# A change to a kernel

A Trainium2 kernel in Tile for eight cores. Each change is traced through the code before it is run; then its result is given, and at the end why.

## The reference

~~~python
import numpy as np
import jax
import jax.numpy as jnp
def _softmax(x, axis=-1):
    return jax.nn.softmax(x, axis=axis)
def _gelu(x):
    return jax.nn.gelu(x, approximate=True)
def _silu(x):
    return jax.nn.silu(x)
def _sigmoid(x):
    return jax.nn.sigmoid(x)
def _layernorm(x, axis=-1, eps=1e-5):
    m = jnp.mean(x, axis=axis, keepdims=True)
    v = jnp.var(x, axis=axis, keepdims=True)
    return (x - m) / jnp.sqrt(v + eps)
def _scatter_add(tgt, idx, src, axis=0):
    return tgt.at[idx].add(src)
def _segment_sum(src, seg, n):
    return jax.ops.segment_sum(src, seg, n)
kernel_name = 'mk_conv_seq_d2_conv_nchw16_375fdd'
def setup_float32(seed: int = 0):
    np.random.seed(seed)
    _w = jnp.asarray
    def _rec_inputs():
        import jax
        import jax.numpy as jnp
        _gk = jax.random.key(0)
        x = -0.000125 + 0.9999 * jax.random.normal(jax.random.fold_in(_gk, 1), (32, 16, 256, 256), jnp.float32)
        return x
    x = _rec_inputs()
    def _L0_conv_setup():
        import jax, jax.numpy as jnp
        import numpy as np
        C = 16
        HID = 128
        B, H, W = (32, 256, 256)
        key = jax.random.key(0)
        ks = jax.random.split(key, 6)
        x = jax.random.normal(ks[0], (B, C, H, W), dtype=jnp.float32)
        conv_w = jax.random.normal(ks[1], (C, C, 3, 3), dtype=jnp.float32) * (1.0 / np.sqrt(C * 9))
        w1 = jax.random.normal(ks[2], (HID, C), dtype=jnp.float32) * (1.0 / np.sqrt(C))
        b1 = jax.random.normal(ks[3], (HID,), dtype=jnp.float32) * 0.01
        w2 = jax.random.normal(ks[4], (C, HID), dtype=jnp.float32) * (1.0 / np.sqrt(HID))
        b2 = jax.random.normal(ks[5], (C,), dtype=jnp.float32) * 0.01
        return {'x': x, 'conv_w': conv_w, 'w1': w1, 'b1': b1, 'w2': w2, 'b2': b2}
    _L0_conv_all = _L0_conv_setup()
    _L0_conv_in = {k: v for k, v in _L0_conv_all.items() if k in ('conv_w', 'w1', 'b1', 'w2', 'b2', )}
    del _L0_conv_all
    def _L1_conv_setup():
        import jax, jax.numpy as jnp
        import numpy as np
        def _conv2d_same(x, w, b):
            y = jax.lax.conv_general_dilated(x, w, window_strides=(1, 1), padding=((1, 1), (1, 1)), dimension_numbers=('NCHW', 'OIHW', 'NCHW'))
            return y + b[None, :, None, None]
        key = jax.random.key(0)
        ks = jax.random.split(key, 5)
        B, C, H, W = (16, 16, 512, 512)
        K = 3
        bound = float(np.sqrt(1.0 / (C * K * K)))
        x = jax.random.normal(ks[0], (B, C, H, W), dtype=jnp.float32)
        w1 = jax.random.uniform(ks[1], (C, C, K, K), minval=-bound, maxval=bound, dtype=jnp.float32)
        b1 = jax.random.uniform(ks[2], (C,), minval=-bound, maxval=bound, dtype=jnp.float32)
        w2 = jax.random.uniform(ks[3], (C, C, K, K), minval=-bound, maxval=bound, dtype=jnp.float32)
        b2 = jax.random.uniform(ks[4], (C,), minval=-bound, maxval=bound, dtype=jnp.float32)
        return {'x': x, 'w1': w1, 'b1': b1, 'w2': w2, 'b2': b2}
    _L1_conv_all = _L1_conv_setup()
    _L1_conv_in = {k: v for k, v in _L1_conv_all.items() if k in ('w1', 'b1', 'w2', 'b2', )}
    del _L1_conv_all
    return {
        "x": x,
        "L0_conv_conv_w": _L0_conv_in["conv_w"],
        "L0_conv_w1": _L0_conv_in["w1"],
        "L0_conv_b1": _L0_conv_in["b1"],
        "L0_conv_w2": _L0_conv_in["w2"],
        "L0_conv_b2": _L0_conv_in["b2"],
        "L1_conv_w1": _L1_conv_in["w1"],
        "L1_conv_b1": _L1_conv_in["b1"],
        "L1_conv_w2": _L1_conv_in["w2"],
        "L1_conv_b2": _L1_conv_in["b2"],
    }
def reference_float32(x, L0_conv_conv_w, L0_conv_w1, L0_conv_b1, L0_conv_w2, L0_conv_b2, L1_conv_w1, L1_conv_b1, L1_conv_w2, L1_conv_b2):
    import jax
    import jax.numpy as jnp
    def _L0_conv_ref(x, conv_w, w1, b1, w2, b2):
        import jax, jax.numpy as jnp
        import numpy as np
        C = 16
        HID = 128
        B, H, W = (32, 256, 256)
        y = jax.lax.conv_general_dilated(x, conv_w, window_strides=(1, 1), padding=((1, 1), (1, 1)), dimension_numbers=('NCHW', 'OIHW', 'NCHW'))
        h = jax.nn.relu(jnp.einsum('bchw,kc->bkhw', y, w1) + b1[None, :, None, None])
        upd = jnp.einsum('bkhw,ck->bchw', h, w2) + b2[None, :, None, None]
        return x + upd
    def _L1_conv_ref(x, w1, b1, w2, b2):
        import jax, jax.numpy as jnp
        import numpy as np
        def _conv2d_same(x, w, b):
            y = jax.lax.conv_general_dilated(x, w, window_strides=(1, 1), padding=((1, 1), (1, 1)), dimension_numbers=('NCHW', 'OIHW', 'NCHW'))
            return y + b[None, :, None, None]
        out = _conv2d_same(x, w1, b1)
        out = jax.nn.relu(out)
        out = _conv2d_same(out, w2, b2)
        return out + x
    def _gn(v, G=8, eps=1e-5):
        B_, C_, H_, W_ = v.shape
        g = v.reshape(B_, G, C_ // G, H_, W_)
        m = jnp.mean(g, axis=(2, 3, 4), keepdims=True)
        s = jnp.var(g, axis=(2, 3, 4), keepdims=True)
        return ((g - m) / jnp.sqrt(s + eps)).reshape(v.shape)
    def _ln_c(v, eps=1e-6):
        m = jnp.mean(v, axis=1, keepdims=True)
        s = jnp.var(v, axis=1, keepdims=True)
        return (v - m) / jnp.sqrt(s + eps)
    def _ln_t(v, eps=1e-5):
        m = jnp.mean(v, axis=-1, keepdims=True)
        s = jnp.var(v, axis=-1, keepdims=True)
        return (v - m) / jnp.sqrt(s + eps)
    def _to_tokens(v):
        B_, C_, H_, W_ = v.shape
        return v.reshape(B_, C_, H_ * W_).transpose(0, 2, 1)
    def _from_tokens(t, like):
        B_, C_, H_, W_ = like.shape
        return t.transpose(0, 2, 1).reshape(B_, C_, H_, W_)
    x = _L0_conv_ref(x, L0_conv_conv_w, L0_conv_w1, L0_conv_b1, L0_conv_w2, L0_conv_b2)
    x = _L1_conv_ref(x, L1_conv_w1, L1_conv_b1, L1_conv_w2, L1_conv_b2)
    return x
_drawn_inputs = setup_float32
def setup_float32(seed=0):
    import zlib
    import numpy as np
    out = dict(_drawn_inputs(seed))
    spreads = {}
    factors = {'L0_conv_b1': 8.0, 'L0_conv_b2': 7.696, 'L1_conv_b1': 4.333}
    for name, (base, spread) in spreads.items():
        noise = np.random.default_rng([zlib.crc32(name.encode()), seed]).standard_normal(out[name].shape)
        drawn = base * np.exp(spread * noise) if base else spread * noise
        out[name] = jnp.asarray(drawn.astype(out[name].dtype))
    for name, factor in factors.items():
        out[name] = (out[name] * factor).astype(out[name].dtype)
    return out
def setup_inputs():
    return {k: jnp.asarray(v).astype(jnp.bfloat16) for k, v in setup_float32(0).items()}
def reference(**inputs):
    out = reference_float32(**{k: v.astype(jnp.float32) for k, v in inputs.items()})
    return jax.tree.map(lambda v: v.astype(jnp.bfloat16), out)
~~~

## The kernel

This version passes the check below.

~~~python
import ml_dtypes
import numpy as np
import concourse.bass as bass
from concourse import mybir
from concourse.libnrt import PhysicalAddress, get_dma_mask_from_physical, logical_to_physical_core_id
BF = mybir.dt.bfloat16
F32 = mybir.dt.float32
ET = mybir.EngineType
ACTF = mybir.ActivationFunctionType
ALU = mybir.AluOpType
NB = 32
ROT = (0, 2)
L1, L2 = 2, 4
BPT = (2, 1, 1)
DIRECT = {(1, 30)} | {(2, b) for b in range(26, NB)}
C1 = {}
C2 = {29: (25, 26), 30: (27,), 31: (28,), 32: (29, 30, 31)}
STORE = {31: (30, 31)}
PUSH = {30: (), 31: (30, 31)}
RT = (5, 8, 5)
HT = (3, 6, 5)
W, FT, LB = 4, 6, 1
def input_shard_spec():
    return {"x": (("core_a", "core_b", "hbm"), None, None, None)}
def grp(s, k):
    return (k + ROT[s]) % 4
def pos(s, r):
    return 32 * grp(s, r // 2) + 16 * (r % 2)
def row_at(s, o):
    return 2 * ((o // 2 - ROT[s]) % 4) + o % 2
def kernel(tc, ins, outs):
    nc = tc.nc
    x, out = ins["x"], outs[0]
    bf = ml_dtypes.bfloat16
    sel = np.zeros((48, 2, 8, 128), np.float32)
    for s in range(2):
        for ci in range(16):
            for o in range(8):
                for kh in range(3):
                    ri = row_at(s, o) + kh - 1
                    if 0 <= ri < 8:
                        sel[kh * 16 + ci, s, o, pos(s, ri) + ci] = 1
    sel_d = nc.inline_tensor(sel.astype(bf), name="sel_c")
    edge = np.zeros((48, 2, 2, 128), np.float32)
    for s in range(2):
        for half, r in ((0, 7), (1, 0)):
            for ci in range(16):
                edge[32 * half + ci, s, half, pos(s, r) + ci] = 1
    edge_d = nc.inline_tensor(edge.astype(bf), name="edge_c")
    idn_d = nc.inline_tensor(np.eye(128, dtype=np.float32).astype(bf), name="idn_c")
    rep_d = nc.inline_tensor(np.tile(np.eye(16, dtype=np.float32), (1, 8)).astype(bf), name="rep_c")
    stage = [nc.dram_tensor(f"stage{b}", [2, 2, 16, 8, 256], BF) for b in range(NB)]
    with (
        tc.tile_pool(name="const", bufs=1) as cpool,
        tc.tile_pool(name="work", bufs=1) as wp,
        tc.tile_pool(name="ps", bufs=1, space=bass.MemoryType.PSUM) as pp,
    ):
        convs = [ins["L0_conv_conv_w"], ins["L1_conv_w1"], ins["L1_conv_w2"]]
        cn = cpool.tile([16, 3, 144], BF, name="cn")
        idn = cpool.tile([128, 128], BF, name="idn")
        selt = cpool.tile([48, 2, 8, 128], BF, name="selt")
        edget = cpool.tile([48, 2, 2, 128], BF, name="edget")
        rep = cpool.tile([16, 128], BF, name="rep")
        w1n = cpool.tile([128, 16], BF, name="w1n")
        w2n = cpool.tile([16, 128], BF, name="w2n")
        b1n = cpool.tile([128, 1], BF, name="b1n")
        bn = cpool.tile([16, 3], BF, name="bn")
        def ring(nm, q, p, n):
            return [
                [cpool.tile([p, BPT[q], 2, 258], BF, name=f"{nm}{q}{s}_{i}") for i in range(n)] for s in range(2)
            ]
        RG = [ring("r", q, 128, RT[q]) for q in range(3)]
        hr = [ring("h", q, 96, HT[q]) for q in range(3)]
        xr, x1r, cr = RG
        def at(q, s, b):
            return RG[q][s][(b // BPT[q]) % RT[q]][:, b % BPT[q]]
        def load_x(s, b, engs):
            t = at(0, s, b)
            k = 0
            for im in range(2):
                src = x[2 * s + im, :, 8 * b : 8 * b + 8, :].rearrange("c r w -> r c w")
                d = t[:, im, 1:257]
                parts = [(d, src)] if s == 0 else [(d[64:128], src[0:4]), (d[0:64], src[4:8])]
                for o, i in parts:
                    engs[k % len(engs)].dma_start(out=o, in_=i)
                    k += 1
        def halo(q, j, eng, strips=(0, 1)):
            for s in strips:
                srct = RG[q][s][j % RT[q]]
                dstt = hr[q][s][j % HT[q]]
                m = 516 * BPT[q] - 2
                for half, r in ((0, 7), (1, 0)):
                    p = pos(s, r)
                    a = srct[p : p + 16].rearrange("p n i w -> p (n i w)")
                    st = a.ap[0][0]
                    v = bass.AP(a.tensor, a.offset, [[st, 16], [1, 3], [1, m]])
                    d = dstt[48 * half : 48 * half + 48].rearrange("p n i w -> p (n i w)")[:, 0:m]
                    eng.dma_start(out=d, in_=v)
        def pads(t, eng):
            eng.memset(t[:, :, :, 0:1], 0.0)
            eng.memset(t[:, :, :, 257:258], 0.0)
        warm0 = cpool.tile([128, 512], BF, name="warm0")
        with tc.manual_schedule(engines={ET.PE, ET.Activation, ET.DVE, ET.SP, ET.Pool}):
            nc.vector.memset(warm0[:], 0.0)
            nc.sync.dma_start(out=cn[:, 0], in_=convs[0][:].rearrange("o i h w -> o (i h w)"))
            nc.gpsimd.dma_start(out=selt[:], in_=sel_d[:])
            nc.scalar.dma_start(out=idn[:], in_=idn_d[:])
            for s in range(2):
                pads(xr[s][0], nc.vector)
            for b in range(2):
                load_x(0, b, [nc.sync])
            load_x(1, 0, [nc.gpsimd])
            load_x(1, 1, [nc.scalar])
            nc.sync.dma_start(out=w1n[:], in_=ins["L0_conv_w1"][:])
            nc.sync.dma_start(out=b1n[:], in_=ins["L0_conv_b1"][:].rearrange("(p o) -> p o", o=1))
            for q in (1, 2):
                nc.scalar.dma_start(out=cn[:, q], in_=convs[q][:].rearrange("o i h w -> o (i h w)"))
            for t in xr[0][1:] + xr[1][1:]:
                pads(t, nc.vector)
            halo(0, 0, nc.sync)
            nc.gpsimd.dma_start(out=w2n[:], in_=ins["L0_conv_w2"][:])
            nc.gpsimd.dma_start(out=rep[:], in_=rep_d[:])
            for q, nm in enumerate(("L0_conv_b2", "L1_conv_b1", "L1_conv_b2")):
                nc.gpsimd.dma_start(out=bn[:, q : q + 1], in_=ins[nm][:].rearrange("(p o) -> p o", o=1))
            load_x(0, 2, [nc.sync])
            load_x(1, 2, [nc.gpsimd])
            load_x(0, 3, [nc.sync])
            load_x(1, 3, [nc.gpsimd])
            for b in (4, 5):
                load_x(0, b, [nc.sync])
                load_x(1, b, [nc.gpsimd])
            nc.gpsimd.dma_start(out=edget[:], in_=edge_d[:])
            halo(0, 1, nc.sync)
            for t in cr[0] + cr[1]:
                pads(t, nc.gpsimd)
        WM, WH, WT, WD = [None] * 3, [None] * 3, [None] * 3, [None] * 3
        def prep_direct(q):
            pw = pp.tile([128, 512], F32, tag="cv", bufs=4, name="pw")
            wd = cpool.tile([128, 2, 2, 3, 32], BF, name=f"wd{q}")
            nc.gpsimd.memset(wd[:], 0.0)
            for s in range(2):
                for half in range(2):
                    j = 96 * s + 48 * half
                    nc.tensor.matmul(pw[:, j : j + 48], edget[:, s, half, :], WT[q][:], start=True, stop=True)
            for s in range(2):
                for half in range(2):
                    j = 96 * s + 48 * half
                    nc.scalar.copy(
                        wd[:, s, half, :, 16 * half : 16 * half + 16],
                        pw[:, j : j + 48].rearrange("p (d c) -> p d c", d=3),
                    )
            WD[q] = wd
        def prep_conv(q):
            hz = cpool.tile([16, 2, 2, 48], BF, name=f"hz{q}")
            wh = cpool.tile([96, 2, 32], BF, name=f"wh{q}")
            eng = nc.gpsimd if q else nc.vector
            copy = nc.scalar.copy if q else nc.vector.tensor_copy
            eng.memset(hz[:], 0.0)
            eng.memset(wh[:], 0.0)
            cv = cn[:, q].rearrange("o (i h w) -> o h i w", i=16, h=3)
            for half in range(2):
                eng.tensor_copy(hz[:, half, half].rearrange("o (i w) -> o i w", w=3), cv[:, 2 * half])
            c3 = cpool.tile([16, 3, 3, 16], BF, name=f"c3{q}")
            eng.tensor_copy(c3[:], cn[:, q].rearrange("o (i h w) -> o w h i", i=16, h=3))
            pt = pp.tile([128, 512], F32, tag="cv", bufs=4, name="pt")
            for d in range(3):
                nc.tensor.matmul(
                    pt[0:48, 16 * d : 16 * d + 16],
                    c3[:, d].rearrange("o h i -> o (h i)"),
                    idn[0:16, 0:16],
                    start=True,
                    stop=True,
                )
            for half in range(2):
                nc.tensor.matmul(
                    pt[0:96, 64 + 16 * half : 80 + 16 * half],
                    hz[:, half].rearrange("o h k -> o (h k)"),
                    idn[0:16, 0:16],
                    start=True,
                    stop=True,
                )
            wt = cpool.tile([48, 48], BF, name=f"wt{q}")
            copy(wt[:], pt[0:48, 0:48])
            copy(wh[:, 0, 0:16], pt[0:96, 64:80])
            copy(wh[:, 1, 16:32], pt[0:96, 80:96])
            WH[q], WT[q] = wh, wt
            WM[q] = []
            yield
            for s in range(2):
                pw = pp.tile([128, 512], F32, tag="cv", bufs=4, name="pw")
                for o in range(8):
                    nc.tensor.matmul(pw[:, 48 * o : 48 * o + 48], selt[:, s, o, :], wt[:], start=True, stop=True)
                wm = cpool.tile([128, 3, 128], BF, name=f"wm{q}{s}")
                wv = wm[:].rearrange("p d (o c) -> p d o c", c=16)
                pv = pw[:, 0:384].rearrange("p (o d c) -> p d o c", o=8, d=3)
                (nc.vector.tensor_copy if s == 0 else nc.scalar.copy)(wv, pv)
                WM[q].append(wm)
                if q:
                    yield
        W1 = cpool.tile([128, 2, 128], BF, name="W1")
        W2 = cpool.tile([128, 2, 32], BF, name="W2")
        b1 = cpool.tile([128, 1], F32, name="b1")
        bias = cpool.tile([128, 3], F32, name="bias")
        b2, c1b, c2b = bias[:, 0:1], bias[:, 1:2], bias[:, 2:3]
        def prep_w1():
            w1r = cpool.tile([128, 2, 4, 2, 16], BF, name="w1r")
            nc.vector.memset(w1r[:], 0.0)
            nc.vector.memset(W2[:], 0.0)
            for par in range(2):
                nc.vector.tensor_copy(w1r[:, par, :, par, :], w1n[:].unsqueeze(1).to_broadcast([128, 4, 16]))
            pw = pp.tile([128, 512], F32, tag="cv", bufs=4, name="pw")
            for par in range(2):
                nc.tensor.matmul(
                    pw[:, 128 * par : 128 * par + 128],
                    w1r[:, par].rearrange("k g r c -> k (g r c)"),
                    idn[:],
                    start=True,
                    stop=True,
                )
            nc.scalar.copy(W1[:], pw[:, 0:256].rearrange("p (a h) -> p a h", a=2))
            nc.vector.tensor_copy(b1[:], b1n[:])
        def prep_w2():
            pw = pp.tile([128, 512], F32, tag="cv", bufs=4, name="pw")
            nc.tensor.matmul(pw[:, 256:272], w2n[:], idn[0:16, 0:16], start=True, stop=True)
            nc.tensor.matmul(pw[:, 272:275], rep[:], bn[:], start=True, stop=True)
            for par in range(2):
                nc.vector.tensor_copy(W2[:, par, 16 * par : 16 * par + 16], pw[:, 256:272])
            nc.vector.tensor_copy(bias[:], pw[:, 272:275])
        yt = {}
        ft = [[cpool.tile([128, 2, 256], BF, name=f"f{s}_{b}") for b in range(FT)] for s in range(2)]
        land = [cpool.tile([128, 4, 2048], BF, name=f"land{k}") for k in range(W)]
        def fin0(s, b, ps):
            t = wp.tile([128, 2, 256], BF, tag=f"y{s}", bufs=3, name=f"y{s}")
            yt[s, b] = t
            nc.scalar.copy(t[:].rearrange("p i w -> p (i w)"), ps[:])
        def fin1(s, b, ps):
            nc.scalar.activation(
                at(2, s, b)[:, :, 1:257], ps[:].rearrange("p (i w) -> p i w", i=2), ACTF.Relu, bias=c1b
            )
        def fin2(s, b, ps):
            nc.vector.scalar_tensor_tensor(
                out=ft[s][b % FT][:],
                in0=ps[:].rearrange("p (i w) -> p i w", i=2),
                scalar=c2b,
                in1=at(1, s, b)[:, :, 1:257],
                op0=ALU.add,
                op1=ALU.add,
            )
        FIN = (fin0, fin1, fin2)
        live = {}
        def waves(q, b, lo, hi):
            if not 0 <= b < NB:
                return
            for w in range(lo, hi):
                if w == 0:
                    live[q] = [pp.tile([128, 512], F32, tag="cv", bufs=4, name="cv") for _ in range(2)]
                pv = [p[:].rearrange("p (i w) -> p i w", i=2) for p in live[q]]
                if w < 6:
                    s, kw = w // 3, w % 3
                    src = at(q, s, b)[:, :, kw : kw + 256]
                    for k in range(4):
                        j = 32 * grp(s, k)
                        alone = (k == 0 and b == 0) or (k == 3 and b == NB - 1) or k in (1, 2)
                        nc.tensor.matmul(
                            pv[s][j : j + 32],
                            WM[q][s][:, kw, j : j + 32],
                            src,
                            start=kw == 0,
                            stop=kw == 2 and alone,
                        )
                else:
                    for kw in range(3) if (q, b) in DIRECT else ():
                        for s in range(2):
                            for half, nb_, k in ((0, b - 1, 0), (1, b + 1, 3)):
                                if 0 <= nb_ < NB:
                                    j = 32 * grp(s, k)
                                    src = at(q, s, nb_)[:, :, kw : kw + 256]
                                    nc.tensor.matmul(
                                        pv[s][j : j + 32], WD[q][:, s, half, kw, :], src, start=False, stop=kw == 2
                                    )
                    for s in range(2) if (q, b) not in DIRECT else ():
                        for half, nb_, k in ((0, b - 1, 0), (1, b + 1, 3)):
                            if 0 <= nb_ < NB:
                                j = 32 * grp(s, k)
                                h = hr[q][s][(nb_ // BPT[q]) % HT[q]][:, nb_ % BPT[q], :, 0:256]
                                nc.tensor.matmul(pv[s][j : j + 32], WH[q][:, half, :], h, start=False, stop=True)
                    for s in range(2):
                        FIN[q](s, b, live[q][s])
        def w1_round(s, im, b):
            hp = [pp.tile([128, 2, 512], F32, tag=f"h{u}", bufs=1, name=f"h{u}") for u in range(2)]
            hs = [wp.tile([128, 2, 512], BF, tag=f"hs{u}", bufs=2, name=f"hs{u}") for u in range(2)]
            for par in range(2):
                for g in range(4):
                    nc.tensor.matmul(
                        hp[g // 2][:, g % 2, 256 * par : 256 * par + 256],
                        W1[32 * g : 32 * g + 32, par, :],
                        yt[s, b][32 * g : 32 * g + 32, im, :],
                        start=True,
                        stop=True,
                    )
            nc.scalar.activation(hs[0][:], hp[0][:], ACTF.Relu, bias=b1[:])
            nc.vector.tensor_scalar(
                out=hs[1][:], in0=hp[1][:], scalar1=b1[:], scalar2=0.0, op0=ALU.add, op1=ALU.max
            )
            return hs
        def w2_round(s, im, b, hs, warm):
            ps = pp.tile([128, 512], F32, tag="cv", bufs=4, name="xp")
            for _ in range(warm):
                for g in range(4):
                    nc.tensor.matmul(
                        ps[32 * g : 32 * g + 32],
                        WM[0][s][:, 1, 32 * g : 32 * g + 32],
                        at(0, s, b)[:, :, 1:257],
                        start=True,
                        stop=True,
                    )
            for par in range(2):
                for g in range(4):
                    nc.tensor.matmul(
                        ps[32 * g : 32 * g + 32, 0:256],
                        W2[:, par, :],
                        hs[g // 2][:, g % 2, 256 * par : 256 * par + 256],
                        start=par == 0,
                        stop=par == 1,
                    )
            nc.vector.scalar_tensor_tensor(
                out=at(1, s, b)[:, im, 1:257],
                in0=ps[:, 0:256],
                scalar=b2,
                in1=at(0, s, b)[:, im, 1:257],
                op0=ALU.add,
                op1=ALU.add,
            )
        with (
            tc.collective(
                replica_groups=[list(range(8))], shared_outs=[t[:] for t in land], sems=2 * NB - W
            ) as cc,
            tc.manual_schedule(engines={ET.PE, ET.Activation, ET.DVE, ET.SP, ET.Pool}),
        ):
            def warmup(n):
                wps = pp.tile([128, 512], F32, tag="cv", bufs=4, name="wps")
                for _ in range(n):
                    for g in range(4):
                        nc.tensor.matmul(
                            wps[32 * g : 32 * g + 32], warm0[:, 0:32], warm0[:], start=True, stop=True
                        )
            prep0 = prep_conv(0)
            warmup(5)
            next(prep0)
            warmup(3)
            next(prep0, None)
            warmup(3)
            waves(0, 0, 0, 6)
            prep_w1()
            for t in x1r[0] + x1r[1]:
                pads(t, nc.vector)
            warmup(5)
            waves(0, 0, 6, 7)
            later = [step for q in (1, 2) for step in (prep_conv(q),) * 3]
            def deliver(b):
                for arm in tc.SwitchCoreId([ET.Pool], n=512):
                    rank = arm.logical % 8
                    node = arm.node_id_4
                    base = arm.logical - rank
                    phys = [logical_to_physical_core_id(base + r, node, trn_type="TRN2") for r in range(8)]
                    assert phys[rank] == int(arm) % 128
                    peer = [PhysicalAddress.from_phys(p, node_id=node) for p in phys]
                    masks = [get_dma_mask_from_physical(p, phys[0]) for p in phys]
                    total = sum(m.bit_count() for m in masks[1:])
                    own = out[:] if rank == 0 else stage[b][:].rearrange("s i c r w -> (s i) c r w")
                    r0 = 8 * b if rank == 0 else 0
                    keep = []
                    for s in range(2):
                        for im in range(2):
                            o = own[2 * s + im, :, r0 : r0 + 8, :].rearrange("c r w -> r c w")
                            f = ft[s][b % FT][:, im]
                            keep += [(o, f)] if s == 0 else [(o[0:4], f[64:128]), (o[4:8], f[0:64])]
                    if rank != 0:
                        for o, f in keep:
                            nc.gpsimd.dma_start(out=o, in_=f)
                        for c in PUSH.get(b, (b,)):
                            if c >= W:
                                cc.wait_inc(cc.sems[NB + c - W], 1, block_collective=True)
                            p = 64 * (rank % 2)
                            cc.remote_dma(
                                land[c % W][p : p + 64, rank // 2],
                                stage[c][:].rearrange("s i c r w -> (s i c) (r w)"),
                                remote_sem=cc.sems[c],
                                pid=peer[0].pnc,
                                routing_id=peer[0].rid,
                                dma_engine_mask=masks[rank],
                            )
                        continue
                    todo = [c for c in STORE.get(b, (b - LB,)) if c >= 0]
                    for o, f in keep[0:2] if todo else keep:
                        nc.gpsimd.dma_start(out=o, in_=f)
                    for c in todo:
                        t = land[c % W]
                        cc.wait_inc(cc.sems[c], total, acquire=[t[:]])
                        o_ = out[:].rearrange("(g n) c h w -> (n c) g (h w)", g=4)[:, :, c * 2048 : (c + 1) * 2048]
                        nc.gpsimd.dma_start(out=o_[64:128, 0], in_=t[64:128, 0])
                        for o, f in keep[2:4]:
                            nc.gpsimd.dma_start(out=o, in_=f)
                        nc.gpsimd.dma_start(out=o_[:, 1], in_=t[:, 1])
                        for o, f in keep[4:6]:
                            nc.gpsimd.dma_start(out=o, in_=f)
                        nc.gpsimd.dma_start(out=o_[:, 2:4], in_=t[:, 2:4])
                        keep = []
                        if 1 <= c <= NB - W:
                            sig = cc.sems[NB + c - 1]
                            m = 0xFFFF
                            for r in range(1, 8):
                                m &= get_dma_mask_from_physical(phys[0], phys[r])
                            bit = [1 << e for e in range(16) if m >> e & 1]
                            cc.remote_sem_update(
                                sig,
                                pid=peer[1].pnc,
                                routing_id=peer[1].rid,
                                dma_engine_mask=bit[0],
                                release=[land[(c - 1) % W][:]],
                            )
                            cc.remote_dma_fused(
                                [
                                    bass.RemoteDMATransfer(
                                        srcs=[],
                                        dsts=[bass.Dst(None, rid=p.rid, pnc=p.pnc, write_sem=sig.sem)],
                                        dma_engine_mask=e,
                                    )
                                    for p, e in zip(peer[2:], bit[1:])
                                ]
                            )
            def after_round(N, i):
                if N < L2:
                    c0, c1 = 5 if N >= L1 else 4, 2
                else:
                    c0, c1 = 7, 5
                p1, p2 = C1.get(N, (N - L1,)), C2.get(N, (N - L2,))
                gaps = (
                    [(0, N + 1, 0, c0)],
                    [(0, N + 1, c0, 7), (1, p1[0], 0, c1)],
                    [(1, p1[0], c1, 7), (2, p2[0], 0, 7)]
                    if len(p2) > 1
                    else [(1, p1[0], c1, 7), (2, p2[0], 0, 3)],
                    [(2, p2[-1], 0 if len(p2) > 1 else 3, 7)],
                )
                if N == NB - 1:
                    gaps = [(1, N - 2, 0, 7)], [(2, N - 3, 0, 3)], [(2, N - 3, 3, 7)], []
                for p in gaps[i]:
                    waves(*p)
                if i == 1 and N < NB and not {(1, N - 1), (1, N + 1)} <= DIRECT:
                    halo(1, N, nc.sync, (0,))
                if i == 2:
                    for b in p1:
                        if 0 <= b < NB and not {(2, b - 1), (2, b + 1)} <= DIRECT:
                            halo(2, b, nc.sync)
                    if len(p2) > 1 or N == NB - 1:
                        deliver(p2[0])
                if i == 3:
                    if N < NB and not {(1, N - 1), (1, N + 1)} <= DIRECT:
                        halo(1, N, nc.sync, (1,))
                    if N in (1, 2, 3):
                        halo(0, N + 1, nc.sync)
                    elif N % 2 and N + 5 < NB:
                        halo(0, (N + 5) // 2, nc.sync)
                    for b in (2 * N + 6, 2 * N + 7) if N < 2 else (N + 8,):
                        for s in range(2) if b < NB else ():
                            load_x(s, b, [nc.gpsimd if s else nc.sync])
                    if L2 <= N < NB - 1:
                        deliver(p2[-1])
            rounds = [(s, im, N) for N in range(NB) for s in range(2) for im in range(2)]
            hs = w1_round(*rounds[0])
            prep_w2()
            for r in range(4 * NB):
                nxt = w1_round(*rounds[r + 1]) if r + 1 < len(rounds) else None
                if r < len(rounds):
                    n, i = r // 4, r % 4
                    w2_round(*rounds[r], hs, (1, 1, 3, 3)[i] if n < L1 else (0, 0, 1, 2)[i] if n < L2 else 0)
                hs = nxt
                after_round(r // 4, r % 4)
                if r and later:
                    next(later.pop(0), None)
                if r == 7:
                    prep_direct(1)
                    prep_direct(2)
            waves(1, NB - 2, 0, 7)
            for b in C2[NB]:
                waves(2, b, 0, 7)
                deliver(b)
                if b == NB - 3:
                    waves(1, NB - 1, 0, 7)
~~~

## The check

Each version is built for the chip and then run in the instruction-level simulator with its race detector on. The run must end, and the outputs must be finite and agree with the reference within bounds. A version can fail by a data race, a semaphore race, a deadlock, NaN or inf, wrong values, a read of memory that it has not written, or a refusal by the build. The simulator fills memory that was never written with NaN and refuses most reads of bytes that still belong to an earlier tile. Tile gives a tile its slot at its first write; tiles of one tag take their slots in the order in which the code first writes them, while other ready work may be reordered; a deadlock over slots is found when the kernel is built.

## Change 1, to the kernel above

~~~diff
--- before.py
+++ after.py
@@ -16,7 +16,7 @@
 C1 = {}
 C2 = {29: (25, 26), 30: (27,), 31: (28,), 32: (29, 30, 31)}
 STORE = {31: (30, 31)}
-PUSH = {30: (), 31: (30, 31)}
+EARLY = 28
 RT = (5, 8, 5)
 HT = (3, 6, 5)
 W, FT, LB = 4, 6, 1
@@ -357,7 +357,19 @@
             warmup(5)
             waves(0, 0, 6, 7)
             later = [step for q in (1, 2) for step in (prep_conv(q),) * 3]
+            def pieces(b, dst, r0):
+                res = []
+                for s in range(2):
+                    for im in range(2):
+                        o = dst[2 * s + im, :, r0 : r0 + 8, :].rearrange("c r w -> r c w")
+                        f = ft[s][b % FT][:, im]
+                        res += [(o, f)] if s == 0 else [(o[0:4], f[64:128]), (o[4:8], f[0:64])]
+                return res
             def deliver(b):
+                staged = stage[b][:].rearrange("s i c r w -> (s i) c r w")
+                if b >= EARLY:
+                    for k, (o, f) in enumerate(pieces(b, staged, 0)):
+                        (nc.scalar if k % 2 else nc.sync).dma_start(out=o, in_=f)
                 for arm in tc.SwitchCoreId([ET.Pool], n=512):
                     rank = arm.logical % 8
                     node = arm.node_id_4
@@ -367,18 +379,11 @@
                     peer = [PhysicalAddress.from_phys(p, node_id=node) for p in phys]
                     masks = [get_dma_mask_from_physical(p, phys[0]) for p in phys]
                     total = sum(m.bit_count() for m in masks[1:])
-                    own = out[:] if rank == 0 else stage[b][:].rearrange("s i c r w -> (s i) c r w")
-                    r0 = 8 * b if rank == 0 else 0
-                    keep = []
-                    for s in range(2):
-                        for im in range(2):
-                            o = own[2 * s + im, :, r0 : r0 + 8, :].rearrange("c r w -> r c w")
-                            f = ft[s][b % FT][:, im]
-                            keep += [(o, f)] if s == 0 else [(o[0:4], f[64:128]), (o[4:8], f[0:64])]
+                    keep = pieces(b, out[:], 8 * b) if rank == 0 else pieces(b, staged, 0)
                     if rank != 0:
-                        for o, f in keep:
+                        for o, f in keep if b < EARLY else ():
                             nc.gpsimd.dma_start(out=o, in_=f)
-                        for c in PUSH.get(b, (b,)):
+                        for c in (b,):
                             if c >= W:
                                 cc.wait_inc(cc.sems[NB + c - W], 1, block_collective=True)
                             p = 64 * (rank % 2)
@@ -458,8 +463,8 @@
                 if i == 3:
                     if N < NB and not {(1, N - 1), (1, N + 1)} <= DIRECT:
                         halo(1, N, nc.sync, (1,))
-                    if N in (1, 2, 3):
-                        halo(0, N + 1, nc.sync)
+                    if N < 2:
+                        halo(0, N + 2, nc.sync)
                     elif N % 2 and N + 5 < NB:
                         halo(0, (N + 5) // 2, nc.sync)
                     for b in (2 * N + 6, 2 * N + 7) if N < 2 else (N + 8,):
~~~

### Trace

1. The hunks in order.
   - Constants: `PUSH` goes, `EARLY = 28` comes.
   - `pieces(b, dst, r0)` is a new helper that builds the six (dst, src) pairs from `ft`.
   - `deliver`: for b >= 28, six DMAs `ft` -> `stage[b]` are issued on SP and Activation before the `SwitchCoreId` arms, on all cores, rank 0 included.
   - Arms: `keep` comes from `pieces`; non-zero ranks store on Pool only for b < 28; the push loop is `for c in (b,)`, touching `stage`, `land`, `cc.sems[c]` and `cc.sems[NB + c - W]`.
   - `after_round`: the halo(0, ...) schedule for N < 4 changes, touching `xr`, `hr[0]` and the SP queue.

2. Halo schedule, old. Prologue: halo(0,0), halo(0,1). N=1,2,3: halo 2, 3, 4. Then `elif` for odd N >= 5: (5+5)//2 = 5, N=7: 6, up to N=25: 15; N=27 gives 32 < 32, false. N = 1 and 3 were taken by the first branch. Sixteen pairs (BPT[0]=2), indices 0..15.

3. Halo schedule, new. N=0: halo 2; N=1: halo 3; N=2: `elif` 2%2=0, none; N=3: 3%2 and 8<32, halo(0,4); N=5: halo 5. All of 0..15 are covered once each.

4. Does the data for the earlier halos exist when they are issued? halo(0,2) reads `xr[s][2]`, blocks 4 and 5, which the prologue loads (`for b in (4, 5)`), before N=0. Closed. halo(0,3) reads blocks 6 and 7. At N=0, i == 3, the loads are `(2 * N + 6, 2 * N + 7)` = 6, 7, issued after the halo lines of N=0. At N=1 halo(0,3) comes first in the code and follows the N=0 loads. Closed. halo(0,4) at N=3 reads slot 4, blocks 8 and 9, loaded at N=1 as (8, 9). Closed.

5. Does an earlier halo overwrite a slot still needed? HT[0]=3: halo 2 goes to slot 2, first use. halo 3 goes to slot 0, which held pair 0 (blocks 0, 1). Block 0's halo is read by waves(0,1,...), nb_=0; block 1's by waves(0,0) and waves(0,2), nb_=1. When is waves(0,2,...,6,7) issued? At N=1, `gaps[1]` is `(0, N+1, c0, 7)`, in i == 1. halo(0,3) is traced at N=1, i == 3, after it. So readers of pair 0 come earlier in the code, and Tile derives the write-after-read wait. halo 4 to slot 1 at N=3 holds pair 1 (blocks 2, 3): block 3 is read by waves(0,4) w=6 at N=3, i=1; before i=3. That placement is the old one anyway.

6. Is each halo traced before its reader? Block 4 is read by waves(0,3) (N=2); halo 2 at N=0. Block 6 by waves(0,5) at N=4; halo 3 at N=1. Block 8 by waves(0,7) at N=6; halo 4 at N=3. Closed. Pads of the columns in `xr` were written in the prologue; the halo's two-element runs over columns 257 and 0 are written.

7. Slot reuse of `xr`: loads are unchanged, RT[0]=5 pairs; block 10 at N=2 goes to pair 5, slot 0. Reader halo(0,0) ran. Block 16 (pair 8, slot 3) is loaded at N=8; halo 3 is earlier than before. Closed.

8. Now the staged writes. deliver(b) for b=28..31: where is each called? C2[31]=(28,) at N=31: i == 2 calls `deliver(p2[0])`, since N == NB-1; p2=(28,). i == 3's bound excludes N=31. At N=30, p2=(27,): deliver(27) at i == 3. N=29 delivers 25 at i=2, 26 at i=3. Then 29, 30, 31 in the tail. Every b is delivered once.

9. Does gaps at N=31 produce ft(28) before deliver(28)? `gaps` is `[(1,29,0,7)], [(2,28,0,3)], [(2,28,3,7)], []`; waves end at i=2 and then deliver(28). fin2 writes `ft[s][28 % 6 = 4]`. Closed. Next writer of slot 4 would be 34, none.

10. Partitions and operands: f[64:128] paired with o[0:4] agrees with pos for s=1: row 0 at 32*((0+2)%4)=64. The source `ft` is bf16, the destination `stage` bf16; no cast, so SP and Activation are permitted (the Trainium skill limits casts and accumulation to GpSimd). Activation is in the manual_schedule engine set, as is SP.

11. Ordering of stage[b] between SP/Activation DMAs and the Pool's remote_dma inside the arms. Does the arm's read of `stage[c]` wait? DMA semaphores are Tile's, since `manual_schedule` fixes order rather than removing dependencies: the passing code writes `ft` from DVE and reads it in arms with no explicit wait, so cross-engine waits reach into an arm. DRAM tensor tracking exists in the old code too, Pool DMA -> remote read of stage with no wait printed. Six DMAs precede on two queues and each has a completion tick. Closed on Tile's tracking. Rank 0 also writes its `stage[b]`, unread; harmless.

12. Push order and credits. Old: b=30 pushed nothing and b=31 pushed 30 and 31; new pushes 30 at b=30. The credit for c is `cc.sems[NB + c - W]`: c=30 needs index 58, c=31 index 59. `sems=2*NB-W`=60, indices 0..59. Rank 0 raises `NB + c' - 1` for c' in 1..28: up to 59 at c'=28. For c=30 c'=27; for c=31 c'=28.

13. When does rank 0 do c'=27, 28? `STORE.get(b, (b-1,))`: c=b-1, so deliver(28) stores 27 and raises sems[58]; deliver(29) stores 28, raises 59, releasing land[27 % 4 = 3]. A non-zero rank in deliver(30) waits for 58, raised in rank 0's deliver(28); in deliver(31) for 59, raised in deliver(29). Rank 0 in deliver(28) waits for sems[27], pushed by the others in their deliver(27). deliver(30) stores 29; deliver(31) stores 30 and 31. No cycle: each needs an earlier step, except rank 0's wait for sems[31] in deliver(31), which needs the others' push in their deliver(31), and that push needs only 59, raised in deliver(29).

14. Does land[30 % 4 = 2] get overwritten early? sems[58] is raised with `release=[land[26 % 4]]`, c'-1=26; its store out of land[2] is finished. Closed. `pieces` uses `own` nowhere stale: `own` and `r0` have no later use in the arm.

15. With `todo`, rank 0's `keep` for b >= 28 goes from `ft` to `out` as before. At b=31 `todo` is (30, 31); keep empties after the first, indices 0..5 all issued. `ft` has concurrent readers only.

16. In deliver(28..31), does SP or Activation blocking hold up compute into a cycle? Their DMAs wait on DVE's fin2, which waits on PE; PE needs Activation's fin1 of waves(1,31), traced after deliver(29)'s Activation DMAs. Those wait for fin2(29), already traced before, depending on earlier work only. No cycle.

17. Weighing: the riskiest access is the Pool remote read of `stage[b]` written by SP and Activation outside the switch; Tile's dependency tracking of the DRAM tensor closes it, though the arm-crossing wait on a DMA queue is the least visible part. Halo slots and credits hold by count. The forecast is that the version passes.

Verdict before the run: it passes the check (chance of passing: 83 in 100).

### Result

The version passed the check.

## Why change 1 passed

A near version gave wrong values:

~~~text
AssertionError: relative error 2.883561e-02 > 2e-2
assert 0.028835609649428356 < 0.02
~~~

From that version to this one (the hunks that bear on the fault; 4 others are left out):

~~~diff
--- before.py
+++ after.py
@@ -462,7 +464,7 @@
                     if N < NB and not {(1, N - 1), (1, N + 1)} <= DIRECT:
                         halo(1, N, nc.sync, (1,))
-                    if N < 3:
+                    if N < 2:
                         halo(0, N + 2, nc.sync)
-                    elif N % 2 and 10 <= N + 5 < NB:
+                    elif N % 2 and N + 5 < NB:
                         halo(0, (N + 5) // 2, nc.sync)
                     for b in (2 * N + 6, 2 * N + 7) if N < 2 else (N + 8,):
~~~

The halo schedule for the first trips is where this could most easily break. `hr[0]` has `HT[0]` = 3 slots of two blocks, so `halo(0, 4)` (blocks 8 and 9) writes slot 1, which holds pair 1 (blocks 2 and 3). The last reader of block 3's edge is `waves(0, 4, ...)` at w = 6, where `nb_` = b - 1 = 3; it is traced at N = 3, i = 1.

With `if N < 2:`, N = 3 falls to the `elif`, and `(3 + 5) // 2` = 4 issues this halo at i = 3 of that trip, after the reader.

The near version has `if N < 3:`, so `halo(0, 4)` comes at N = 2, i = 3. Blocks 8 and 9 are loaded by then, but slot 1 is overwritten one trip early. Block 4's top row then takes block 9's last row in place of block 3's. Write and read are still ordered, so the likely result is a finite error with no race report, as the message 2.883561e-02 > 2e-2 shows.

The rule comes from the code: a ring slot may be refilled only after its last reader has been traced. The message names no buffer, and the near version's four other hunks are not printed here, but the printed hunk by itself makes this wrong read.

The new `stage` stores are ordered before the remote read by Tile's dependency tracking.

On a chip. No chip run of this version is shown, and a pass in the simulator leaves that open.

The trace in hindsight. The forecast was right. Step 5 decided it: halo 4 goes to slot 1, and block 3 is read "by waves(0,4) w=6 at N=3, i=1; before i=3". That is the ordering the near version breaks.

Step 6 is false in "two-element runs": `v` takes three overlapping runs, shifted by one element, of m = 516 * 2 - 2 = 1030 elements each for q = 0.

Step 11 rested on a guess about Tile's tracking of `stage` across queues and into a switch arm; the passing run settles that for the simulator only. Step 17 names that access as the riskiest, while the near version's run puts the risk in the halo slot. The credit counts of steps 12 to 14 recount correctly.

To carry over. When a prefetch into a ring is moved to an earlier trip, check that the slot's last reader is traced before the new place as well as that the source data is loaded, because a correctly ordered early overwrite raises no race.
